# A change to a kernel

A Trainium2 kernel in raw Bass. Each change is traced through the code before it is run; then its result is given, and at the end why.

## The inputs

From the reference program:

~~~python
kernel_name = 'mk_adaln_attn_ffn_d1_seqx_r4_9a31cd'
~~~

The reference program's inputs, by name, type and shape:

~~~text
x: float32 [4, 512, 256]
cond_256: float32 [4, 64]
L0_cond_q_right: float32 [4, 64]
L0_cond_spectral_gate: float32 [1, 1, 1, 64]
L0_attn_Wq: float32 [256, 256]
L0_attn_bq: float32 [256]
L0_attn_Wk: float32 [256, 256]
L0_attn_bk: float32 [256]
L0_attn_Wv: float32 [256, 256]
L0_attn_bv: float32 [256]
L0_cond2_Wq: float32 [256, 256]
L0_cond2_Wk: float32 [256, 256]
L0_cond2_Wv: float32 [256, 256]
L0_cond2_Wo: float32 [256, 256]
L0_cond2_g1w: float32 [256, 64]
L0_cond2_g1b: float32 [256]
L0_cond2_b1w: float32 [256, 64]
L0_cond2_b1b: float32 [256]
L0_cond2_g2w: float32 [256, 64]
L0_cond2_g2b: float32 [256]
L0_cond2_b2w: float32 [256, 64]
L0_cond2_b2b: float32 [256]
L0_cond2_gate_w: float32 [1024, 256]
L0_cond2_hid_w: float32 [1024, 256]
L0_cond2_out_w: float32 [256, 1024]
L0_ffn_weight_int8: int8 [256, 256]
L0_ffn_weight_scale: float32 [256, 1]
L0_ffn_bias: float32 [256]
~~~

## The kernel

This version passes the check below. Parts that the changes do not touch are left out, as marked.

~~~python
from contextlib import ExitStack
import numpy as np
import concourse.bass as bass
from concourse import mybir
ALU = mybir.AluOpType
ACT = mybir.ActivationFunctionType
AX = mybir.AxisListType
F32 = mybir.dt.float32
F32R = mybir.dt.float32r
BF16 = mybir.dt.bfloat16
I32 = mybir.dt.int32
I8 = mybir.dt.int8
P = 128
B, T, D = 4, 512, 256
C = D // P
NT = T // P
HEADS, DH = 16, 16
HG = 4
GROUPS = HEADS // HG
HID = 1024
NF = HID // P
QD = 64
DT = 64
EPS_Q, EPS_N, EPS_S = 1e-8, 1e-6, 1e-5
MASKED = -3e38
ROUND = 1.5 * 2.0 ** 23
RSQRT_SEED = 0x5F3759DF
PARTS = 3
ROWS = DH * 6
SHIFT = 2
M_ORDER = []
# ... lines 32 to 36 left out
NM = len(M_ORDER)
M_TURN = [M_ORDER.index(("turn", g)) for g in range(GROUPS)]
STEPS = GROUPS * NT * 2
Q_AFTER_F = 2
M_BEHIND = {4: (1, 1, 1, 1, 1, 1), 5: (1, 1, 2, 1, 1, 2), 6: (1, 1, 2, 1, 1, 2), 7: (1, 1, 1, 1, 1, 1, 1, 1, 1, 1)}
PRODUCT_AT = 3
M_AHEAD = sum(sum(v) for v in M_BEHIND.values())
DOWN_LAG = 2
WARM = (14, 2, 12, 13, 4, 5, 8, 10, 12, 12, 28)
OUT_ORDER = (3, 0, 1, 2)
OUT_TILES = [(b, m, m == 1 and b != OUT_ORDER[-1]) for b in OUT_ORDER for m in range(C)]
SPREAD_AT = 1
X3_AT = (0, 3)
TURN_O = 12
X_AT = 12
STK = 16 * 6
M_AHEAD_FIRST = 27
M_PER_STEP = [2, 1, 2, 1, 2, 1, 2, 1, 2, 2, 2, 2, 3, 2, 3, 2, 2, 2, 3, 1, 1, 2, 1, 1] + [2] * 8
M_PER_STEP_FIRST = [3, 3, 3, 3, 3, 3, 4, 3, 2, 2, 2, 2, 2, 1, 2, 1, 2, 2, 2, 3, 2, 3, 2, 2] + [2] * 8
def m_bank(p, first):
    return 4 + p % (4 if first and p < M_AHEAD_FIRST else 2)
def m_schedule(first):
    at, plan = M_AHEAD_FIRST if first else M_AHEAD, []
    for t in range(STEPS):
        n = (M_PER_STEP_FIRST if first else M_PER_STEP)[t]
        plan.append(list(range(at, min(at + n, NM))))
        at = min(at + n, NM)
    return plan
def rotation_tables():
    sl = np.array([[1, -1, -1, -1], [1, 1, -1, 1], [1, 1, 1, -1], [1, -1, 1, 1]], np.float32)
    sr = np.array([[1, -1, -1, -1], [1, 1, 1, -1], [1, -1, 1, 1], [1, 1, -1, 1]], np.float32)
    conj = np.array([1, -1, -1, -1], np.float32)
    sr = sr * np.array([[conj[k ^ j] for j in range(4)] for k in range(4)], np.float32)
    return sl, sr
def build(nc, xT, rot, cst, wa, ba, bv, wq2, wo, wg, wu, wd, gbw, gbb, condT, w8, ws8, onesr, out):
    with ExitStack() as ctx:
        def sb(name, shape, dt=F32, c=ctx):
            return c.enter_context(nc.sbuf_tensor(name, shape, dt))
        def sem(name):
            return ctx.enter_context(nc.semaphore(name))
        pairs = [ctx.enter_context(nc.psum_tensor(f"banks{2 * i}{2 * i + 1}", [P, 2, 512], F32)) for i in range(4)]
        bank = [pairs[i // 2][:, i % 2, :] for i in range(8)]
# ... lines 79 to 91 left out
        gball = sb("gball", [P, B, 8])
        gb1, gb2 = sb("gb1", [P, 4]), sb("gb2", [P, 4])
        sc8 = sb("sc8", [P, 4])
        small = sb("small", [P, 80])
        xf = sb("xf", [P, C, T])
        sqr = sb("sqr", [P, 2, T])
        xh, xl = sb("xh", [P, C, T], F32R), sb("xl", [P, C, T], F32R)
        x1b, x3b = sb("x1b", [P, C, T]), sb("x3b", [P, C, T])
        vx = sb("vx", [P, NT, HEADS, 2 * DH])
        onat, oraw = sb("onat", [P, NT, D]), sb("oraw", [P, 2, T])
# ... lines 102 to 108 left out
        def scope(*tensors):
            with ExitStack() as c:
                got = [sb(*t, c=c) for t in tensors]
            return got
        h1h, h1l, h2h, h2l, sg, hf, swh, swl = scope(
            ("h1h", [P, C, T], F32R), ("h1l", [P, C, T], F32R), ("h2h", [P, C, T], F32R), ("h2l", [P, C, T], F32R),
            ("sg", [P, 2, T], F32), ("hf", [P, 2, T], F32), ("swh", [P, 3, T], F32R), ("swl", [P, 3, T], F32R))
        SL = T + 384 + 256 + 128
# ... lines 117 to 125 left out
        ctx.enter_context(nc.sbuf_tensor("region1", [P, 36 * 256], F32))
# ... lines 127 to 130 left out
        ctx.enter_context(nc.sbuf_tensor("region2", [P, 32 * 256], F32))
        (qp,) = scope(("qp", [P, 4, 3, T], BF16))
        oh, ol = scope(("oh", [P, C, T], F32R), ("ol", [P, C, T], F32R))
        q8, yt = scope(("q8", [P, B, C, T], BF16), ("yt", [P, 2, T], F32))
        ctx.enter_context(nc.sbuf_tensor("region3", [P, 12 * 256], F32))
        x1d = nc.dram_tensor("x1d", [B, P, C, T], F32).ap()
        x3d = nc.dram_tensor("x3d", [B, P, C, T], F32).ap()
        qpd = nc.dram_tensor("qpd", [C, 2, PARTS, P, T], BF16).ap()
        rowd = nc.dram_tensor("rowd", [GROUPS, SHIFT, HG * T], BF16).ap()
# ... lines 140 to 147 left out
        x1_ps, x1_ok = sem("x1_ps"), sem("x1_ok")
        nrm = [dict((n, sem(f"{n}_{k}")) for n in ("sq_ok", "sqs_ok", "sum_ps", "chain", "bc_ps", "hf_ok", "hh_ok", "hl_ok", "gb_ok")) for k in (1, 2)]
        qkv2_ps, qa_ok, r_ok, qb_ok, qc_ok, vx_ok = (sem(n) for n in ("qkv2_ps", "qa_ok", "r_ok", "qb_ok", "qc_ok", "vx_ok"))
        qp_out, stk = [sem("q_out"), sem("k_out")], [sem(f"stk{g}") for g in range(GROUPS)]
        m_ps, m_ok, nb_ok = sem("m_ps"), sem("m_ok"), sem("nb_ok")
        row_out, row_in = sem("row_out"), [sem("row_in0"), sem("row_in1")]
        st_ps, exp_ok, pv_ps, oraw_ok, ot_ps, rzo_ok, on_ok = (sem(n) for n in ("st_ps", "exp_ok", "pv_ps", "oraw_ok", "ot_ps", "rzo_ok", "on_ok"))
        of_ps, oh_ok, ol_ok, wo_ps, x2_ok = (sem(n) for n in ("of_ps", "oh_ok", "ol_ok", "wo_ps", "x2_ok"))
        g_ps, u_ps, sg_ok, hf_ok, swh_ok, swl_ok, d_ps, x3_ok, am_ok = (sem(n) for n in ("g_ps", "u_ps", "sg_ok", "hf_ok", "swh_ok", "swl_ok", "d_ps", "x3_ok", "am_ok"))
        gmax_ok, xs_ok, ra_ok, rb_ok, q8_ok, y_ps, yt_ok, y_ok = (sem(n) for n in ("gmax_ok", "xs_ok", "ra_ok", "rb_ok", "q8_ok", "y_ps", "yt_ok", "y_ok"))
        x1c_ok, y_pool = sem("x1c_ok"), sem("y_pool")
        block = ctx.enter_context(nc.Block())
        def x1_of(b):
            return x1b[:, :, :] if b == B - 1 else xr1[:, b, :, :]
        def x3_of(b):
            return x3b[:, :, :] if b == B - 1 else xr3[:, b, :, :]
        def jcols(j):
            at = sum(T - P * i for i in range(j))
            return at, at + T - P * j
        @block.sync
        def _(sp):
# ... lines 169 to 181 left out
            def row(n, g):
                sp.wait_ge(m_ok, n * NM + M_TURN[g] + 1)
                sp.dma_start(rowd[g].rearrange("s (r l) -> r s l", l=P), nb[:, g % 2, :, :]).then_inc(row_out, 16)
                sp.wait_ge(row_out, n * 16 * GROUPS + 16 * (g + 1))
                sp.dma_start(qs[ROWS:ROWS + SHIFT, HG * g:HG * (g + 1), :],
                             rowd[g].rearrange("s (h l) -> s h l", l=T)).then_inc(row_in[g % 2], 16)
            def body(old, new):
                if new is not None:
                    sp.wait_ge(x1_ok, new * 2 + 2)
                    sp.dma_start(x1d[new], x1b[:, :, :]).then_inc(x1_out, 16)
                    for ct in range(C):
                        for op in range(2):
# ... lines 194 to 197 left out
                        def stack_rows(op, g):
                            parts = qpd[ct, op].rearrange("s (d h) t -> s d h t", d=DH)[:, :, HG * (g % 2):HG * (g % 2 + 1), :]
                            stack, heads = (qs, ks)[op], slice(HG * g, HG * (g + 1))
                            if op == 0:
                                twice = parts[0:2].rearrange("s d h t -> (s d) h t").unsqueeze(0).broadcast_to([2, 2 * DH, HG, T])
                                sp.dma_start(stack[0:4 * DH, heads, :], twice).then_inc(stk[g], 16)
                            else:
                                for i in range(2):
                                    twice = parts[1 + i:2 + i].broadcast_to([2, DH, HG, T])
                                    sp.dma_start(stack[2 * DH * i:2 * DH * (i + 1), heads, :], twice).then_inc(stk[g], 16)
                            sp.dma_start(stack[4 * DH:ROWS, heads, :], parts[0:3:2]).then_inc(stk[g], 16)
                        sp.wait_ge(qp_out[0], new * 32 + 16 * ct + 16)
                        stack_rows(0, 2 * ct)
                        sp.wait_ge(qp_out[1], new * 32 + 16 * ct + 16)
                        stack_rows(1, 2 * ct)
                        stack_rows(0, 2 * ct + 1)
                        stack_rows(1, 2 * ct + 1)
                    row(new, 0)
                if new is not None:
                    row(new, 1)
                    if old is not None:
                        sp.wait_ge(x3_ok, old * 2 + 2)
                        sp.dma_start(x3d[old], x3b[:, :, :]).then_inc(x3_out, 16)
                    sp.wait_ge(nrm[0]["hh_ok"], new * 2 + 2)
                    sp.wait_ge(nrm[0]["hl_ok"], new * 2 + 2)
                    nxt = new + 1
                    sp.dma_start(xf[:, :, :], xT[nxt].rearrange("(k p) t -> p k t", p=P)).then_inc(x_in, 16)
                    row(new, 2)
                    row(new, 3)
            body(None, 0)
            with sp.Fori(0, B - 1) as i:
                body(i, i + 1)
            sp.wait_ge(pv_ps, B * STEPS)
            for b in range(B - 1):
                sp.dma_start(xr3[:, b, :, :], x3d[b]).then_inc(re_in[b], 16)
                sp.dma_start(xr1[:, b, :, :], x1d[b]).then_inc(re_in[b], 16)
            for i, (b, m, by_pool) in enumerate(OUT_TILES):
                count = sum(1 for tile in OUT_TILES[:i + 1] if tile[2] == by_pool)
                sp.wait_ge(y_pool if by_pool else y_ok, count)
                sp.dma_start(out[b, P * m:P * (m + 1), :], x1_of(b)[:, m, :]).then_inc(y_out, 16)
            sp.wait_ge(y_out, 16 * B * C)
            sp.wait_ge(x1_out, 16 * B)
            sp.wait_ge(x3_out, 16 * (B - 1))
            sp.wait_ge(x_in, 16 * (B + 1))
        @block.tensor
        def _(pe):
            def mm(o, l, r, start, stop):
                return nc.tensor.matmul(o, l, r, start=start, stop=stop)
            def mm3(o, lh, ll, rh, rl, start, stop):
                mm(o, lh, rh, start, False)
                mm(o, lh, rl, False, False)
                return mm(o, ll, rh, False, stop)
            def norm_sum(k, n, bk):
                s = nrm[k]
                pe.wait_ge(s["sqs_ok"], n + 1)
                for tt in range(NT):
                    last = mm(bank[bk][:, tt:tt + 1], sqr[:, 0, P * tt:P * (tt + 1)], onesc[:, 0:1], True, True)
                last.then_inc(s["sum_ps"], 1)
            def norm_spread(k, n, bk):
                s = nrm[k]
                pe.wait_ge(s["chain"], n * CH + CH)
                for tt in range(NT):
                    last = mm(bank[bk][:, P * tt:P * (tt + 1)], nr[:, tt:tt + 1].broadcast_to([P, P]), ident[:, :], True, True)
                last.then_inc(s["bc_ps"], 1)
            def max_entry(n, p, first):
                bk = bank[m_bank(p, first)]
                before = [i for i in range(p) if m_bank(i, first) == m_bank(p, first)]
                if before:
                    pe.wait_ge(m_ok, n * NM + before[-1] + 1)
                else:
                    pe.wait_ge(vx_ok, n * 2 + p % 2 + 1)
                kind, u = M_ORDER[p]
                if kind == "max":
                    g, c, lt = u // (HG * NT), u % (HG * NT) // NT, u % NT
                    h = HG * g + c
                    if u % (HG * NT) == 0:
                        pe.wait_ge(stk[g], n * STK + STK)
                    mm(bk[:, :], qs[0:ROWS, h, P * lt:P * (lt + 1)], ks[0:ROWS, h, :], True, True).then_inc(m_ps, 1)
                else:
                    pe.wait_ge(m_ok, n * NM + M_ORDER.index(("max", (u + 1) * HG * NT - 1)) + 1)
                    nc.tensor.transpose(bk[0:HG * NT, 0:P], nmx[:, u % 2, :], ident[:, :]).then_inc(m_ps, 1)
            def pv(n, q, between=lambda: None):
                g, mt, pair = q // 8, q % 8 // 2, q % 2
                if q % 8 == 0 and g >= 2:
                    pe.wait_ge(on_ok, n * GROUPS + g - 1)
                for j in range(2):
                    if j == 1:
                        between()
                    c = 2 * pair + j
                    last = mm(bank[6 + g % 2][32 * c:32 * c + 32, :], vx[:, mt, HG * g + c, :], p2[:, q // 2 % 4, c, :],
                              mt == 0, mt == NT - 1)
                last.then_inc(pv_ps, 1)
            def turn_o(n, g):
                pe.wait_ge(oraw_ok, n * GROUPS + g + 1)
                for lt in range(NT):
                    last = nc.tensor.transpose(bank[6 + g % 2][:, P * lt:P * (lt + 1)], oraw[:, g % 2, P * lt:P * (lt + 1)], ident[:, :])
                last.then_inc(ot_ps, 1)
            def keep_warm(n, bk):
                for _ in range(n):
                    mm(bank[bk][:, :], idle[:, 0:P], idle[:, :], True, True)
            pe.wait_ge(idle_ok, 1)
            keep_warm(WARM[0], 0)
            pe.wait_ge(su_dve, SU_MT)
            pe.wait_ge(ld_w1, 16)
            for i, (c0, c1, ct) in enumerate(W1_PIECES):
                for kt in range(C):
                    last = mm(bank[4 + i][:, 0:c1 - c0], mt_[:, kt, P * ct:P * (ct + 1)], st1[:, kt, c0:c1],
                              kt == 0, kt == C - 1)
                last.then_inc(su_pe, 1)
            pe.wait_ge(ld_misc, 16 * 6)
            def body(old, new):
                if new is not None:
                    pe.wait_ge(xh_ok, new + 1)
                    pe.wait_ge(xl_ok, new + 1)
                    if old is None:
                        pe.wait_ge(su_dve, SU_W1_QK)
                for u in range(4):
                    if old is not None and u == 1:
                        pe.wait_ge(exp_ok, old * STEPS + STEPS)
                        pv(old, STEPS - 1)
                        if new is None:
                            keep_warm(WARM[4], 4)
                    if old is not None and u == 3:
                        turn_o(old, GROUPS - 1)
                        if new is None:
                            keep_warm(WARM[5], 4)
                    if new is not None:
                        for kt in range(C):
                            last = mm3(bank[u][:, :], w1h[:, kt, P * u:P * (u + 1)], w1l[:, kt, P * u:P * (u + 1)],
                                       xh[:, kt, :], xl[:, kt, :], kt == 0, kt == C - 1)
                        last.then_inc(qkv1_ps, 1)
                if old is not None:
                    pe.wait_ge(on_ok, old * GROUPS + GROUPS)
                    for ct in range(C):
                        for lt in range(NT):
                            last = nc.tensor.transpose(bank[6 + ct][:, P * lt:P * (lt + 1)], onat[:, lt, P * ct:P * (ct + 1)], ident[:, :])
                        last.then_inc(of_ps, 1)
                if new is not None:
                    if old is None:
                        pe.wait_ge(su_dve, SU_W1)
                    for vv in range(2):
                        for j in range(2):
                            tt = 2 * vv + j
                            for kt in range(C):
                                last = mm3(bank[4 + vv][:, D * j:D * (j + 1)], xh[:, kt, P * tt:P * (tt + 1)], xl[:, kt, P * tt:P * (tt + 1)],
                                           w1h[:, kt, 2 * D:3 * D], w1l[:, kt, 2 * D:3 * D], kt == 0, kt == C - 1)
                        last.then_inc(qkv1_ps, 1)
                if new is None:
                    keep_warm(WARM[6], 4)
                if old is not None:
                    pe.wait_ge(oh_ok, old * 2 + 2)
                    pe.wait_ge(ol_ok, old * 2 + 2)
                    for m in range(C):
                        for kt in range(C):
                            last = mm3(bank[6 + m][:, :], woh[:, kt, P * m:P * (m + 1)], wol[:, kt, P * m:P * (m + 1)],
                                       oh[:, kt, :], ol[:, kt, :], kt == 0, kt == C - 1)
                        last.then_inc(wo_ps, 1)
                if new is not None:
                    pe.wait_ge(qk1l_ok, new * 4 + 4)
                    for jt in range(NT):
                        for ct in range(C):
                            last = mm3(bank[jt][:, 0:T - P * jt], q1h[:, 2 + ct, P * jt:P * (jt + 1)], q1l[:, 2 + ct, P * jt:P * (jt + 1)],
                                       q1h[:, ct, P * jt:T], q1l[:, ct, P * jt:T], ct == 0, ct == C - 1)
                        last.then_inc(lg_ps, 1)
                if new is None:
                    keep_warm(WARM[7], 4)
                if old is not None:
                    norm_sum(1, old, 6)
                if new is None:
                    keep_warm(WARM[8], 4)
                if new is not None:
                    pe.wait_ge(vt_ok, new * 2 + 2)
                    for m in range(C):
                        for kt in range(C):
                            mm3(bank[4 + m][:, :], mih[:, kt, P * m:P * (m + 1)], mil[:, kt, P * m:P * (m + 1)],
                                xh[:, kt, :], xl[:, kt, :], kt == 0, False)
                    pe.wait_ge(v1h_ok, new * 2 + 2)
                    pe.wait_ge(v1l_ok, new * 2 + 2)
                    for jt in range(NT):
                        if old is not None and jt == SPREAD_AT:
                            norm_spread(1, old, 6)
                        pe.wait_ge(ph_ok, new * NT + jt + 1)
                        pe.wait_ge(pl_ok, new * NT + jt + 1)
                        a, b = jcols(jt)
                        for m in range(C):
                            last = mm3(bank[4 + m][:, P * jt:T], v1h[:, jt, P * m:P * (m + 1)], v1l[:, jt, P * m:P * (m + 1)],
                                       ph[:, a:b], pl[:, a:b], False, jt == NT - 1)
                            if jt == NT - 1:
                                last.then_inc(x1_ps, 1)
                else:
                    norm_spread(1, old, 6)
                    keep_warm(WARM[9], 4)
                def down(f, slot, half=range(C)):
                    pe.wait_ge(swh_ok, old * NF + f + 1)
                    pe.wait_ge(swl_ok, old * NF + f + 1)
                    for m in half:
                        last = mm3(bank[6 + m][:, :], wdh[:, f, P * m:P * (m + 1)], wdl[:, f, P * m:P * (m + 1)],
                                   swh[:, f % 3, :], swl[:, f % 3, :], f == 0, f == NF - 1)
                        if m == C - 1:
                            last.then_inc(d_ps, 1)
                        m_behind(min(f + DOWN_LAG, NF - 1), slot + m)
                if old is not None:
                    if new is None or not isinstance(old, int):
                        pe.wait_ge(su_pool, SU_POOL)
                ahead = iter(range(M_AHEAD))
                def m_behind(f, slot):
                    if new is not None and old is not None and f in M_BEHIND and slot < len(M_BEHIND[f]):
                        for _ in range(M_BEHIND[f][slot]):
                            max_entry(new, next(ahead), False)
                def qk2(u):
                    op, ct = u % 2, u // 2
                    if u >= 2:
                        pe.wait_ge(r_ok, new * 4 + u - 1)
                    c0 = D * op + P * ct
                    for kt in range(C):
                        if u == 0:
                            pe.wait_ge(nrm[0]["hh_ok"], new * 2 + kt + 1)
                            pe.wait_ge(nrm[0]["hl_ok"], new * 2 + kt + 1)
                        last = mm3(bank[4 + u % 2][:, :], w2h[:, kt, c0:c0 + P], w2l[:, kt, c0:c0 + P],
                                   h1h[:, kt, :], h1l[:, kt, :], kt == 0, kt == C - 1)
                    last.then_inc(qkv2_ps, 1)
                for f in range(NF):
                    for j, (wh, wl, s) in enumerate(((wgh, wgl, g_ps), (wuh, wul, u_ps))):
                        if old is not None and f >= 2:
                            pe.wait_ge(sg_ok if j == 0 else hf_ok, old * NF + f - 1)
                        for kt in range(C):
                            if old is not None:
                                if f == 0 and j == 0:
                                    pe.wait_ge(nrm[1]["hh_ok"], old * 2 + kt + 1)
                                    pe.wait_ge(nrm[1]["hl_ok"], old * 2 + kt + 1)
                                last = mm3(bank[2 * (f % 2) + j][:, :], wh[:, kt, P * f:P * (f + 1)], wl[:, kt, P * f:P * (f + 1)],
                                           h2h[:, kt, :], h2l[:, kt, :], kt == 0, kt == C - 1)
                                if kt == C - 1:
                                    last.then_inc(s, 1)
                            m_behind(f, 2 * j + kt)
                    if f == 0 and old is None:
                        pe.wait_ge(ld_gb, 16 * 3)
                        for i in range(8):
                            last = mm(bank[7][:, 4 * i:4 * i + 4], gbwt[:, i // 2, P * (i % 2):P * (i % 2 + 1)], condt[:, :], True, True)
                        last.then_inc(su_pe, 1)
                        keep_warm(WARM[1], 6)
                    if f == 0 and new is not None:
                        norm_sum(0, new, 4)
                    if f == 0 and old is None:
                        keep_warm(WARM[2], 6)
                    if f == 1 and new is not None:
                        norm_spread(0, new, 4)
                    if f == 1 and old is None:
                        keep_warm(WARM[3], 6)
                    if f == Q_AFTER_F and new is not None:
                        if old is None:
                            pe.wait_ge(su_dve, SU_W2)
                        qk2(0)
                        qk2(1)
                    between = f == Q_AFTER_F and new is not None
                    if old is not None and f >= DOWN_LAG:
                        down(f - DOWN_LAG, 4, range(1) if between else range(C))
                    if between:
                        qk2(2)
                        qk2(3)
                        if old is not None:
                            down(f - DOWN_LAG, 4, range(1, C))
                        for vv in range(2):
                            pe.wait_ge(r_ok, new * 4 + 3 + vv)
                            for j in range(2):
                                tt = 2 * vv + j
                                for kt in range(C):
                                    last = mm3(bank[4 + vv][:, D * j:D * (j + 1)], h1h[:, kt, P * tt:P * (tt + 1)], h1l[:, kt, P * tt:P * (tt + 1)],
                                               w2h[:, kt, 2 * D:3 * D], w2l[:, kt, 2 * D:3 * D], kt == 0, kt == C - 1)
                            last.then_inc(qkv2_ps, 1)
                if old is not None:
                    down(NF - 2, 6)
                    down(NF - 1, 8)
                if new is None:
                    return
                if old is None:
                    for p in range(M_AHEAD_FIRST):
                        max_entry(new, p, True)
                if old is not None:
                    pe.wait_ge(hf_ok, old * NF + NF)
                plan = m_schedule(old is None)
                for t in range(STEPS):
                    g, mt, pair = t // 8, t % 8 // 2, t % 2
                    if t % 8 == 0:
                        pe.wait_ge(row_in[g % 2], new * 32 + 16 * (g // 2 + 1))
                    if t >= 2:
                        pe.wait_ge(exp_ok, new * STEPS + t - 1)
                    entries = iter(plan[t])
                    def one_max():
                        p = next(entries, None)
                        if p is not None:
                            max_entry(new, p, old is None)
                    for j in range(2):
                        h = HG * g + 2 * pair + j
                        last = mm(bank[2 * (t % 2) + j][:, :], ks[:, h, P * mt:P * (mt + 1)], qs[:, h, :], True, True)
                        if j == 0 and t % 2 == 1:
                            one_max()
# ... lines 495 to 497 left out
                    if t in (2, 10) and old is not None:
                        pe.wait_ge(x3_ok, old * 2 + (1 if t == 2 else 2))
                    if t >= 2:
                        pv(new, t - 2, one_max if t % 2 == 0 else lambda: None)
                    for _ in plan[t]:
                        one_max()
# ... lines 504 to 512 left out
            for i, b in enumerate(OUT_ORDER):
                pe.wait_ge(q8_ok, i + 1)
                for m in range(C):
                    for kt in range(C):
                        last = mm(bank[2 * i + m][:, :], w8b[:, kt, P * m:P * (m + 1)], q8[:, b, kt, :], kt == 0, kt == C - 1)
                    last.then_inc(y_ps, 1)
        @block.scalar
        def _(act):
            def copy(o, i):
                return nc.scalar.activation(o, i, ACT.Copy)
            act.wait_ge(x_in, 16)
            copy(xh[:, :, :], xf[:, :, :]).then_inc(xh_ok, 1)
# ... lines 525 to 533 left out
            def body(old, new):
# ... lines 535 to 541 left out
                if old is not None:
                    for ct in range(C):
                        act.wait_ge(of_ps, old * 2 + ct + 1)
                        copy(oh[:, ct, :], bank[6 + ct][:, :]).then_inc(oh_ok, 1)
                if new is not None:
                    for vv in range(2):
                        act.wait_ge(vt_ok, new * 2 + vv + 1)
                        copy(v1h[:, 2 * vv:2 * vv + 2, :], vt[:, 2 * vv:2 * vv + 2, :]).then_inc(v1h_ok, 1)
                if old is not None:
                    for m in range(C):
                        act.wait_ge(x2_ok, old * 2 + m + 1)
                        nc.scalar.activation(sqr[:, m, :], x3b[:, m, :], ACT.Square).then_inc(nrm[1]["sq_ok"], 1)
                if new is not None:
                    def scaled(jt):
                        a, b = jcols(jt)
                        act.wait_ge(rz1_ok, new * NT + jt + 1)
                        nc.scalar.activation(ph[:, a:b], pf[:, a:b], ACT.Copy, scale=rz1[:, jt:jt + 1]).then_inc(ph_ok, 1)
# ... lines 559 to 568 left out
                def norm_high(k, n, gb, high):
                    for ct in range(C):
                        act.wait_ge(nrm[k]["hf_ok"], n * 2 + ct + 1)
                        nc.scalar.activation(high[:, ct, :], xf[:, ct, :], ACT.Identity, bias=gb[:, 2 + ct:3 + ct]).then_inc(nrm[k]["hh_ok"], 1)
                if old is not None:
                    norm_high(1, old, gb2, h2h)
                if new is not None:
                    for m in range(C):
                        act.wait_ge(x1_ps, new * 2 + m + 1)
                        nc.scalar.activation(sqr[:, m, :], bank[4 + m][:, :], ACT.Square).then_inc(nrm[0]["sq_ok"], 1)
                def silu(f):
                    act.wait_ge(g_ps, old * NF + f + 1)
                    if f >= 2:
                        act.wait_ge(hf_ok, old * NF + f - 1)
                    nc.scalar.activation(sg[:, f % 2, :], bank[2 * (f % 2)][:, :], ACT.Silu).then_inc(sg_ok, 1)
                def high(f):
                    act.wait_ge(hf_ok, old * NF + f + 1)
                    if f >= 3:
                        act.wait_ge(d_ps, old * NF + f - 2)
                    copy(swh[:, f % 3, :], hf[:, f % 2, :]).then_inc(swh_ok, 1)
                for f in range(NF):
                    if f == Q_AFTER_F and new is not None:
                        norm_high(0, new, gb1, h1h)
                    if old is not None:
                        silu(f)
# ... lines 594 to 602 left out
                        def second(u):
                            act.wait_ge(r_ok, new * 4 + u + 1)
                            copy(qp[:, u, 1, :], sqr[:, u % 2, :]).then_inc(qb_ok, 1)
# ... lines 606 to 615 left out
                if new is None:
                    return
                for t in range(STEPS):
                    act.wait_ge(st_ps, new * STEPS + t + 1)
# ... lines 620 to 644 left out
        def _(dve):
            def tt(o, a, b, op):
                return nc.vector.tensor_tensor(o, a, b, op)
            def rsqrt(x, y, s, base):
                w = x.shape[1]
                nc.vector.tensor_scalar(y.bitcast(I32), x.bitcast(I32), -0.5, float(RSQRT_SEED), ALU.mult, ALU.add).then_inc(s, 1)
                at = base + 1
                for _ in range(3):
# ... lines 653 to 658 left out
                    at = at + 3
                return at
            def norm_rsqrt(k, n, bk):
                s = nrm[k]
                dve.wait_ge(s["sum_ps"], n + 1)
                nc.vector.tensor_scalar(nxs, bank[bk][:, 0:NT], 1.0 / D, EPS_N, ALU.mult, ALU.add).then_inc(s["chain"], 1)
                dve.wait_ge(s["chain"], n * CH + 1)
                rsqrt(nxs, nr, s["chain"], n * CH + 1)
            def norm_apply(k, n, bk, src, gb):
                s = nrm[k]
                if k == 0:
                    dve.wait_ge(x1_ok, n * 2 + 2)
                dve.wait_ge(s["gb_ok"], n + 1)
                dve.wait_ge(s["bc_ps"], n + 1)
                for ct in range(C):
                    nc.vector.scalar_tensor_tensor(xf[:, ct, :], src[:, ct, :], gb[:, ct:ct + 1], bank[bk][:, :],
                                                   ALU.mult, ALU.mult).then_inc(s["hf_ok"], 1)
            def norm_low(k, n, gb, high, low):
                s = nrm[k]
                for ct in range(C):
                    dve.wait_ge(s["hh_ok"], n * 2 + ct + 1)
                    nc.vector.scalar_tensor_tensor(low[:, ct, :], xf[:, ct, :], gb[:, 2 + ct:3 + ct], high[:, ct, :].bitcast(F32),
                                                   ALU.add, ALU.subtract).then_inc(s["hl_ok"], 1)
            def normalise(n, g):
                dve.wait_ge(ot_ps, n * GROUPS + g + 1)
                rzo = rzos[g % 2]
                o = bank[6 + g % 2][:, :].rearrange("p (t c e) -> p t c e", t=NT, c=HG)
                nc.vector.reciprocal(rzo.rearrange("p (t c e) -> p t c e", t=NT, e=1), o[:, :, :, DH:DH + 1]).then_inc(rzo_ok, 1)
                dve.wait_ge(rzo_ok, n * GROUPS + g + 1)
                tt(onat[:, :, HG * DH * g:HG * DH * (g + 1)].rearrange("p t (c e) -> p t c e", c=HG), o[:, :, :, 0:DH],
                   rzo.rearrange("p (t c e) -> p t c e", t=NT, e=1).broadcast_to([P, NT, HG, DH]), ALU.mult).then_inc(on_ok, 1)
            def max_entry(n, p, first):
# ... lines 691 to 693 left out
                if kind == "max":
                    i = u % (HG * NT)
                    nc.vector.tensor_reduce(nmx[:, u // (HG * NT) % 2, i:i + 1], bk[:, :], AX.X, ALU.max, negate=True).then_inc(m_ok, 1)
                else:
                    if u >= 2:
                        dve.wait_ge(row_out, n * 16 * GROUPS + 16 * (u - 1))
# ... lines 700 to 704 left out
            def done(ins):
                ins.then_inc(su_dve, 1)
                k[0] += 1
                return k[0]
            def step(ins):
                dve.wait_ge(su_dve, done(ins))
# ... lines 711 to 753 left out
            def body(old, new):
                def low1(u):
                    dve.wait_ge(qk1h_ok, new * 4 + u + 1)
                    nc.vector.scalar_tensor_tensor(q1l[:, u, :], bank[u][:, :], bqk[:, u:u + 1], q1h[:, u, :].bitcast(F32),
                                                   ALU.add, ALU.subtract).then_inc(qk1l_ok, 1)
                if new is not None:
                    if old is not None:
                        nc.vector.tensor_copy(gb1[:, :].unsqueeze(1), gball[:, bass.ds(new, 1), 0:4]).then_inc(nrm[0]["gb_ok"], 1)
                    low1(0)
                    low1(1)
                if old is not None:
                    nc.vector.tensor_copy(gb2[:, :].unsqueeze(1), gball[:, bass.ds(old, 1), 4:8]).then_inc(nrm[1]["gb_ok"], 1)
                    normalise(old, GROUPS - 1)
                if new is not None:
                    low1(2)
                    low1(3)
                if old is not None:
                    for ct in range(C):
                        dve.wait_ge(oh_ok, old * 2 + ct + 1)
                        tt(ol[:, ct, :], bank[6 + ct][:, :], oh[:, ct, :].bitcast(F32), ALU.subtract).then_inc(ol_ok, 1)
                if new is not None:
                    for vv in range(2):
# ... lines 776 to 778 left out
                if old is not None:
                    for m in range(C):
                        dve.wait_ge(wo_ps, old * 2 + m + 1)
                        tt(x3b[:, m, :], bank[6 + m][:, :], x1b[:, m, :], ALU.add).then_inc(x2_ok, 1)
                def column_max(jt):
                    dve.wait_ge(lg_ps, new * NT + jt + 1)
                    tt(bank[jt][:, 0:P], bank[jt][:, 0:P], mask[:, :], ALU.add).then_inc(masked_ok, 1)
                    dve.wait_ge(masked_ok, new * NT + jt + 1)
                    nc.vector.tensor_reduce(nm1[:, jt:jt + 1], bank[jt][:, 0:T - P * jt], AX.X, ALU.max, negate=True).then_inc(nm1_ok, 1)
                def column_sum(jt):
                    dve.wait_ge(p1_ok, new * NT + jt + 1)
                    nc.vector.reciprocal(rz1[:, jt:jt + 1], z1[:, jt:jt + 1]).then_inc(rz1_ok, 1)
                def low_p(jt):
                    a, b = jcols(jt)
                    dve.wait_ge(ph_ok, new * NT + jt + 1)
                    nc.vector.scalar_tensor_tensor(pl[:, a:b], pf[:, a:b], rz1[:, jt:jt + 1], ph[:, a:b].bitcast(F32),
                                                   ALU.mult, ALU.subtract).then_inc(pl_ok, 1)
                if new is not None:
                    column_max(0)
                if old is not None:
                    dve.wait_ge(nrm[1]["sq_ok"], old * 2 + 2)
                    tt(sqr[:, 0, :], sqr[:, 0, :], sqr[:, 1, :], ALU.add).then_inc(nrm[1]["sqs_ok"], 1)
                if new is not None:
                    column_max(1)
                    column_max(2)
                    column_sum(0)
                    column_max(3)
                    column_sum(1)
                    low_p(0)
                if old is not None:
                    norm_rsqrt(1, old, 6)
                if new is not None:
                    column_sum(2)
                    low_p(1)
                    column_sum(3)
                    low_p(2)
                    low_p(3)
                if new is None:
                    dve.wait_ge(xl_ok, B + 1)
                if old is not None:
                    norm_apply(1, old, 6, x3b, gb2)
                    norm_low(1, old, gb2, h2h, h2l)
                def product(f):
                    dve.wait_ge(sg_ok, old * NF + f + 1)
                    dve.wait_ge(u_ps, old * NF + f + 1)
                    if f >= 2:
                        dve.wait_ge(swh_ok, old * NF + f - 1)
                        dve.wait_ge(swl_ok, old * NF + f - 1)
                    tt(hf[:, f % 2, :], bank[2 * (f % 2) + 1][:, :], sg[:, f % 2, :], ALU.mult).then_inc(hf_ok, 1)
                if new is not None:
                    dve.wait_ge(nrm[0]["sq_ok"], new * 2 + 1)
                    nc.vector.tensor_copy(x1b[:, 0, :], bank[4][:, :]).then_inc(x1_ok, 1)
                    dve.wait_ge(nrm[0]["sq_ok"], new * 2 + 2)
                    tt(sqr[:, 0, :], sqr[:, 0, :], sqr[:, 1, :], ALU.add).then_inc(nrm[0]["sqs_ok"], 1)
                    nc.vector.tensor_copy(x1b[:, 1, :], bank[5][:, :]).then_inc(x1_ok, 1)
                if old is None:
                    dve.wait_ge(su_pe, 1 + len(W1_PIECES))
                    dve.wait_ge(ld_gb, 16 * 3)
                    tt(gball[:, :, :], bank[7][:, 0:32].rearrange("p (i b) -> p b i", b=B), gbbt[:, :].unsqueeze(1).broadcast_to([P, B, 8]), ALU.add).then_inc(su_dve, 1)
                    dve.wait_ge(su_dve, SU_ALL + 1)
                    nc.vector.tensor_copy(gb1[:, :], gball[:, 0, 0:4]).then_inc(nrm[0]["gb_ok"], 1)
                ahead = iter(range(M_AHEAD))
                def m_behind(f, a, b):
                    if new is not None and old is not None and f in M_BEHIND:
                        for _ in range(sum(M_BEHIND[f][a:b])):
                            max_entry(new, next(ahead), False)
                for f in range(NF):
                    m_behind(f, 0, PRODUCT_AT)
                    if old is not None:
                        product(f)
                    if f == 0 and new is not None:
                        norm_rsqrt(0, new, 4)
                    if f == 1 and new is not None:
                        norm_apply(0, new, 4, x1b, gb1)
                        norm_low(0, new, gb1, h1h, h1l)
                    if f == Q_AFTER_F and new is not None:
                        def third(u):
                            dve.wait_ge(qb_ok, new * 4 + u + 1)
                            dve.wait_ge(r_ok, new * 4 + u + 1)
                            tt(qp[:, u, 2 - 2 * (u % 2), :], sqr[:, u % 2, :], qp[:, u, 1, :], ALU.subtract).then_inc(qc_ok, 1)
                        for u in range(4):
                            dve.wait_ge(qa_ok, new * 4 + u + 1)
                            if u >= 2:
                                dve.wait_ge(qb_ok, new * 4 + u - 1)
                                dve.wait_ge(qc_ok, new * 4 + u - 1)
                            tt(sqr[:, u % 2, :], bank[4 + u % 2][:, :], qp[:, u, 2 * (u % 2), :], ALU.subtract).then_inc(r_ok, 1)
                            if u == 1:
                                third(0)
                                third(1)
                        third(2)
                        third(3)
                    m_behind(f, PRODUCT_AT, None)
                if old is None:
                    for p in range(M_AHEAD_FIRST):
                        max_entry(new, p, True)
                def down_added(m):
                    if m == 0:
                        dve.wait_ge(d_ps, old * NF + NF)
                    tt(x3b[:, m, :], bank[6 + m][:, :], x3b[:, m, :], ALU.add).then_inc(x3_ok, 1)
                def largest():
                    dve.wait_ge(x3_ok, old * 2 + 2)
                    nc.vector.tensor_reduce(acur, x3b[:, :, :], AX.XY, ALU.max, apply_absolute_value=True).then_inc(am_ok, 1)
                    dve.wait_ge(am_ok, old * 2 + 1)
                    tt(amax, amax, acur, ALU.max).then_inc(am_ok, 1)
                if new is None:
                    for m in range(C):
                        down_added(m)
                    largest()
                    return
                plan = m_schedule(old is None)
                for t in range(STEPS):
                    for p in plan[t]:
                        max_entry(new, p, old is None)
                    if old is not None and t in X3_AT:
                        down_added(X3_AT.index(t))
                    if t > TURN_O and (t - TURN_O) % 8 == 1:
                        normalise(new, (t - TURN_O) // 8)
                    if t == STEPS - 8 and old is not None:
                        largest()
                dve.wait_ge(x1_out, new * 16 + 16)
                if old is not None:
                    dve.wait_ge(x3_out, old * 16 + 16)
# ... lines 901 to 910 left out
            def scale_and_round(k):
                b = OUT_ORDER[k]
                x = x3_of(b)
                if b != B - 1:
                    dve.wait_ge(re_in[b], 32)
                nc.vector.tensor_scalar(x, x, xinv, ROUND, ALU.mult, ALU.add).then_inc(ra_ok, 1)
            def whole(k):
                dve.wait_ge(ra_ok, k + 1)
                b = OUT_ORDER[k]
                nc.vector.tensor_scalar(q8[:, b, :, :], x3_of(b), ROUND, 127.0, ALU.subtract, ALU.min).then_inc(rb_ok, 1)
            def clamp(k):
                dve.wait_ge(rb_ok, k + 1)
                b = OUT_ORDER[k]
                nc.vector.tensor_scalar(q8[:, b, :, :], q8[:, b, :, :], -128.0, None, ALU.max).then_inc(q8_ok, 1)
            def finish(i):
                b, m, _ = OUT_TILES[i]
                x1 = x1_of(b)[:, m, :]
                dve.wait_ge(x1c_ok, B * C)
                dve.wait_ge(y_ps, i + 1)
                nc.vector.scalar_tensor_tensor(x1, bank[i][:, :], rzos[0][:, m:m + 1], x1, ALU.mult, ALU.add).then_inc(y_ok, 1)
            def finish_batch(k):
                for i in range(C * k, C * (k + 1)):
                    if not OUT_TILES[i][2]:
                        finish(i)
# ... lines 935 to 944 left out
        def _(pool):
            def low(o, a, b):
                return nc.gpsimd.tensor_tensor(o, a, b, ALU.subtract)
            stage = [x3b[:, 0, :], x3b[:, 1, :]]
            chunks = []
# ... lines 950 to 955 left out
            def load(i):
                dst = stage[i % 2] if chunks[i][3] is None else stage[i % 2].rearrange("p (f o) -> p f o", o=D)
                pool.dma_start(dst, chunks[i][0]).then_inc(ld_st[i % 2], 16)
            nc.gpsimd.memset(vx[:, :, :, :], 1.0).then_inc(su_pool, 1)
# ... lines 960 to 967 left out
            def split(i):
                pool.wait_ge(ld_st[i % 2], 16 * (i // 2 + 1))
                _, wh, wl, dd = chunks[i]
                src = stage[i % 2] if dd is None else stage[i % 2].rearrange("p (f o) -> p f o", o=D)
                nc.gpsimd.tensor_scalar(wh, src, 0.0, 1.0, ALU.add, ALU.mult).then_inc(su_pool, 1)
                pool.wait_ge(su_pool, SU_POOL_W8 + 1 + 2 * i)
                low(wl, src, wh.bitcast(F32)).then_inc(su_pool, 1)
                if i + 2 < len(chunks):
                    pool.wait_ge(su_pool, SU_POOL_W8 + 2 + 2 * i)
                    load(i + 2)
# ... lines 978 to 993 left out
            def low_h(old, f):
                pool.wait_ge(swh_ok, old * NF + f + 1)
                low(swl[:, f % 3, :], hf[:, f % 2, :], swh[:, f % 3, :].bitcast(F32)).then_inc(swl_ok, 1)
# ... lines 997 to 1010 left out
CH = 11
SU_MT = 19
SU_MI = 21
# ... lines 1014 to 1016 left out
SU_ALL = 29
SU_POOL_W8 = 3
SU_POOL = SU_POOL_W8 + 2 * 12
W1_PIECES = [(c0, c1, ct) for c0, c1 in ((0, 2 * D), (2 * D, 3 * D)) for ct in range(C)]
def kernel(**inputs):
# ... lines 1022 to 1032 left out
        for kt in range(2):
# ... lines 1034 to 1045 left out
    for kt in range(2):
# ... lines 1047 to 1068 left out
    }
    nc = bacc.Bacc("TRN2", target_bir_lowering=False, num_devices=1)
    args = [nc.dram_tensor(n, a.shape, mybir.dt.from_np(a.dtype), kind="ExternalInput").ap() for n, a in arrays.items()]
    out = nc.dram_tensor("out", (B, D, T), F32, kind="ExternalOutput").ap()
    build(nc, *args, out)
    res = run_bass_kernel_spmd(nc, [arrays], core_ids=[0])
    return cc(np.asarray(res.results[0]["out"]).transpose(0, 2, 1))
~~~

## The check

Each version is built for the chip and then run in the instruction-level simulator with its race detector on. The run must end, and the outputs must be finite and agree with the reference within bounds. A version can fail by a data race, a semaphore race, a deadlock, NaN or inf, wrong values, a read of memory that it has not written, or a refusal by the build. The simulator fills memory that was never written with NaN and refuses most reads of bytes that still belong to an earlier tile. The race detector takes semaphore waits and drains, with what follows from them, as order. Queue order serves between TensorE's matmuls and transposes, except in the row-tile case below; on another engine it does not order a compute instruction's write after an earlier compute instruction's read, whatever the distance. It also counts as data races, when nothing orders them, two engines on one PSUM bank and 32-partition quadrant, reads included; two matmuls from different row tiles of one tiling mode into one bank and quadrant; and two Pool instructions in which different Q7 cores both read or both write the same 16 partitions, the cores being counted from each operand's start partition. A wait on an engine's compute instruction covers its earlier compute instructions. Most reads of SBUF or PSUM bytes last written under another tensor's name are refused, padding included.

## Change 1, to the kernel above

~~~diff
--- before.py
+++ after.py
@@ -243,10 +243,12 @@
         def _(pe):
             def mm(o, l, r, start, stop):
                 return nc.tensor.matmul(o, l, r, start=start, stop=stop)
-            def mm3(o, lh, ll, rh, rl, start, stop):
+            def mm3(o, lh, ll, rh, rl, start, stop, rl_ready=None):
                 mm(o, lh, rh, start, False)
-                mm(o, lh, rl, False, False)
-                return mm(o, ll, rh, False, stop)
+                mm(o, ll, rh, False, False)
+                if rl_ready:
+                    pe.wait_ge(*rl_ready)
+                return mm(o, lh, rl, False, stop)
             def norm_sum(k, n, bk):
                 s = nrm[k]
                 pe.wait_ge(s["sqs_ok"], n + 1)
@@ -345,12 +347,13 @@
                 if new is None:
                     keep_warm(WARM[6], 4)
                 if old is not None:
-                    pe.wait_ge(oh_ok, old * 2 + 2)
-                    pe.wait_ge(ol_ok, old * 2 + 2)
                     for m in range(C):
                         for kt in range(C):
+                            pe.wait_ge(oh_ok, old * 2 + kt + 1)
+                            if kt == 0:
+                                pe.wait_ge(ol_ok, old * 2 + m + 1)
                             last = mm3(bank[6 + m][:, :], woh[:, kt, P * m:P * (m + 1)], wol[:, kt, P * m:P * (m + 1)],
-                                       oh[:, kt, :], ol[:, kt, :], kt == 0, kt == C - 1)
+                                       oh[:, kt, :], ol[:, kt, :], kt == 0, kt == C - 1, (ol_ok, old * 2 + kt + 1))
                         last.then_inc(wo_ps, 1)
                 if new is not None:
                     pe.wait_ge(qk1l_ok, new * 4 + 4)
@@ -412,9 +415,9 @@
                     for kt in range(C):
                         if u == 0:
                             pe.wait_ge(nrm[0]["hh_ok"], new * 2 + kt + 1)
-                            pe.wait_ge(nrm[0]["hl_ok"], new * 2 + kt + 1)
                         last = mm3(bank[4 + u % 2][:, :], w2h[:, kt, c0:c0 + P], w2l[:, kt, c0:c0 + P],
-                                   h1h[:, kt, :], h1l[:, kt, :], kt == 0, kt == C - 1)
+                                   h1h[:, kt, :], h1l[:, kt, :], kt == 0, kt == C - 1,
+                                   (nrm[0]["hl_ok"], new * 2 + kt + 1) if u == 0 else None)
                     last.then_inc(qkv2_ps, 1)
                 for f in range(NF):
                     for j, (wh, wl, s) in enumerate(((wgh, wgl, g_ps), (wuh, wul, u_ps))):
@@ -424,9 +427,9 @@
                             if old is not None:
                                 if f == 0 and j == 0:
                                     pe.wait_ge(nrm[1]["hh_ok"], old * 2 + kt + 1)
-                                    pe.wait_ge(nrm[1]["hl_ok"], old * 2 + kt + 1)
                                 last = mm3(bank[2 * (f % 2) + j][:, :], wh[:, kt, P * f:P * (f + 1)], wl[:, kt, P * f:P * (f + 1)],
-                                           h2h[:, kt, :], h2l[:, kt, :], kt == 0, kt == C - 1)
+                                           h2h[:, kt, :], h2l[:, kt, :], kt == 0, kt == C - 1,
+                                           (nrm[1]["hl_ok"], old * 2 + kt + 1) if f == 0 and j == 0 else None)
                                 if kt == C - 1:
                                     last.then_inc(s, 1)
                             m_behind(f, 2 * j + kt)
@@ -441,7 +444,7 @@
                     if f == 0 and old is None:
                         keep_warm(WARM[2], 6)
                     if f == 1 and new is not None:
-                        norm_spread(0, new, 4)
+                        norm_spread(0, new, 5)
                     if f == 1 and old is None:
                         keep_warm(WARM[3], 6)
                     if f == Q_AFTER_F and new is not None:
@@ -849,7 +852,7 @@
                     if f == 0 and new is not None:
                         norm_rsqrt(0, new, 4)
                     if f == 1 and new is not None:
-                        norm_apply(0, new, 4, x1b, gb1)
+                        norm_apply(0, new, 5, x1b, gb1)
                         norm_low(0, new, gb1, h1h, h1l)
                     if f == Q_AFTER_F and new is not None:
                         def third(u):
~~~

### Trace

1. Hunks in order.
 - `mm3`: the second product becomes `mm(o, ll, rh, ...)` and the third `mm(o, lh, rl, False, stop)`. An optional wait `rl_ready` sits before the third. Every caller is touched.
 - Wo product: waits on `oh_ok` and `ol_ok` for both tiles are replaced by per-tile waits inside the loops. Banks 6 and 7, tensors `oh`, `ol`.
 - `qk2`: for u == 0 the `nrm[0]["hl_ok"]` wait moves into `mm3`. Banks 4 and 5, tensors `h1h`, `h1l`.
 - Gate product at f == 0, j == 0: the `nrm[1]["hl_ok"]` wait moves into `mm3`. Bank 0, tensors `h2h`, `h2l`.
 - PE `norm_spread(0, new, 4)` becomes bank 5.
 - DVE `norm_apply(0, new, 4, ...)` becomes bank 5.

2. `mm3` flags. The first matmul has `start`, the second has False/False, and the third has False/`stop`. With kt = 0 start is True and with kt = 1 stop is True, so each group opens once, on its first instruction. The returned instruction is the last issued, so `last.then_inc(...)` still covers all three. The Trainium skill on TensorE says matmuls start and complete in program order. A wait between the second and third leaves the group open, and no other matmul can enter between them, since the wait is in PE's own stream.
 Does any caller lack readiness of `ll` now that it is used second? qkv1 waits `xh_ok` and `xl_ok`, and `xl` as `ll` in the V product falls under the same waits. The logits wait `qk1l_ok` for all 4. The x1 product waits `v1h_ok`, `v1l_ok`, `ph_ok` and `pl_ok` before the call. `down` waits `swh_ok` and `swl_ok`. All of these pass no `rl_ready`, and all operands are awaited earlier. The sum is the same three products; only fp32 addition order differs, which is rounding size.

3. Wo product, old = 0, `oh_ok` and `ol_ok` starting at 0.
 - m = 0, kt = 0: wait oh_ok >= 1, wait ol_ok >= 1, two matmuls with `oh[:, 0]`, wait ol_ok >= 1, third with `ol[:, 0]`.
 - m = 0, kt = 1: wait oh_ok >= 2, two matmuls with `oh[:, 1]`, wait ol_ok >= 2, third with `ol[:, 1]`.
 - m = 1, kt = 0: waits 1 and 2; kt = 1: waits 2 and 2. All already met.
 Can bank 6 be overwritten while still read? Its readers are ACT `copy(oh[:, ct, :], bank[6 + ct][:, :])` and DVE `tt(ol[:, ct, :], bank[6 + ct][:, :], ...)`, ct = 0. DVE waits `oh_ok` 1 first, so ol_ok >= 1 covers both. While PE writes bank 6, ACT and DVE may read bank 7: another bank, so no collision.
 Bank 7 is first written at m = 1 and requires ol_ok >= 2, which follows DVE's read of bank 7 and, through oh_ok 2, ACT's. The line `pe.wait_ge(ol_ok, old * 2 + m + 1)` closes it. Middle trip old = 1: base 2, waits 3 and 4. Last trip old = 3: 7 and 8. These counts match two increments per batch.

4. Does `oh`/`ol` sharing bytes with `qp` expose stale data? Each read touches only a ct slice whose own increment has been awaited. `qp` is next written only after `qkv2_ps`, incremented by PE after these reads. For the consumer side, `wo_ps` for m = 0 still comes after ol_ok >= 2, so DVE's write of `x3b` sees the same state as before. Closed.

5. Deadlock in that block? ACT copies ct = 0 and 1 need only `of_ps`, already issued by PE before. DVE's `ol` writes need only `oh_ok`. DVE reaches `wo_ps` after both `ol` writes. There is no cycle.

6. Gate at f = 0, j = 0. kt = 0: wait hh_ok >= old*2 + 1, two matmuls into bank 0 with `h2h[:, 0]`, wait hl_ok >= old*2 + 1, third with `h2l[:, 0]`. kt = 1 does the same with +2. j = 1 passes None, and by then both hl values are met.
 What did the removed early wait protect besides `h2l`? Bank 0's last readers. With new present they are column-max on DVE and the ACT exponential of column 0. PE has waited `pl_ok` to new*4 + 4, and DVE's `low_p` comes after `column_sum`, which waits `p1_ok`. With new None the last readers are the attention exponentials, and PE waited `exp_ok` at old*STEPS + STEPS. Neither depends on `hl_ok`.
 Bank 6, read by DVE `norm_apply(1, old, 6, ...)`, is next written by `down(0)` at f = 2, after `swh_ok`, far downstream. With new None `keep_warm(WARM[9], 4)` writes bank 4, not 6. Closed.

7. Spread in bank 5, PE side. The statistics of `norm_sum(0, new, 4)` stay in bank 4, and `norm_rsqrt(0, new, 4)` still reads bank 4: a match. Bank 5 held the x1 product m = 1. Its readers are ACT `activation(sqr[:, m, :], bank[4 + m][:, :], ACT.Square)` and DVE `tensor_copy(x1b[:, 1, :], bank[5][:, :])`.
 That copy is issued after the `sqs_ok` add, so `sqs_ok` alone would not cover it. `norm_spread` waits `pe.wait_ge(s["chain"], n * CH + CH)`. The chain is 1 for `nxs`, 1 for the seed, and 3 rounds of 3: 11 = CH. It is issued on DVE at f = 0, after the copy, and a wait on a DVE instruction covers its earlier ones. ACT's second square is covered because DVE waited `sq_ok` at new*2 + 2 before the copy. So bank 5 is free at f = 1.
 The interior of `rsqrt` is partly left out; its count is consistent with `at + 3` per round.

8. Does anything on PE write bank 5 between the spread and the read? After the spread come `keep_warm(WARM[3], 6)` and the f = 2 gate and up products in banks 0 and 1. `M_BEHIND` starts at f = 4. The next write of banks 4/5 is `qk2`.

9. `qk2(0)`, new = 0: wait hh_ok >= 1, then two matmuls write bank 4. At that moment DVE may be running `norm_apply` ct = 1, since ACT's `norm_high` ct = 0 needs only hf_ok 1. Is that a collision? DVE reads bank 5 there, PE writes bank 4: different banks, which is what the move achieves. Had both stayed on bank 4 this would collide.
 Other readers of bank 4: DVE `nxs` read, covered by the chain wait; the x1 copy and ACT square, covered by `sqs_ok`.

10. `qk2(1)` writes bank 5, with no wait of its own (u < 2). Is DVE's ct = 1 read of bank 5 finished? PE at `qk2(0)` kt = 1 waited hh_ok >= new*2 + 2. ACT increments that after hf_ok >= new*2 + 2, incremented by the ct = 1 `norm_apply`. PE also waited hl_ok >= new*2 + 2, issued later on DVE. Both precede `qk2(1)` in PE's stream, so it is ordered. Middle trip new = 2: base 4, waits 5 and 6, the same chain. `h1l` for u = 1..3 is covered by the same hl wait.

11. Hang check around f = 2: PE waits hh_ok; ACT's `norm_high(0, ...)` sits before `silu(2)` and needs hf_ok; DVE's `norm_apply` at f = 1 needs `bc_ps`, already issued by PE at f = 1. `norm_low` needs hh_ok only. No cycle. Each of these semaphores has one incrementing engine in order, so no wait can be met by a different increment.

12. Weighing. No fault was found. The riskiest new access is the `qk2(0)` write of bank 4 while DVE may still be in `norm_apply`; `norm_apply(0, new, 5, x1b, gb1)` closes it, and the hh_ok wait at kt = 1 closes bank 5 for `qk2(1)`. The reordered additions differ only by rounding. The forecast is that the version passes.

Verdict before the run: it passes the check (chance of passing: 93 in 100).

### Result

The version passed the check.

## Why change 1 passed

A near version failed with a data race:

~~~text
PsumBankConflict: PSUM bank conflict (core 0): PE WRITE(banks45) and the earlier DVE READ(banks45) both use PSUM bank 4, partitions 0-31, and nothing orders them: the earlier instruction is DVE instruction #70 and engine PE is only synchronized with DVE instructions through #69.
[cut]
~~~

From that version to this one:

~~~diff
--- before.py
+++ after.py
@@ -445,5 +445,5 @@
                         keep_warm(WARM[2], 6)
                     if f == 1 and new is not None:
-                        norm_spread(0, new, 4)
+                        norm_spread(0, new, 5)
                     if f == 1 and old is None:
                         keep_warm(WARM[3], 6)
@@ -853,5 +853,5 @@
                         norm_rsqrt(0, new, 4)
                     if f == 1 and new is not None:
-                        norm_apply(0, new, 4, x1b, gb1)
+                        norm_apply(0, new, 5, x1b, gb1)
                         norm_low(0, new, gb1, h1h, h1l)
                     if f == Q_AFTER_F and new is not None:
~~~

The easiest place to break is `qk2(0)`, which writes `bank[4]`. Its early `hl_ok` wait moved behind two matmuls, so those two now wait only for `hh_ok` at `new * 2 + kt + 1`. At kt = 0, ACT grants that after the first `norm_apply` multiply, while DVE may still be in the second, reading the spread bank. The old `hl_ok` wait covered both multiplies, because `norm_low` is issued after them on DVE.

`norm_apply(0, new, 5, x1b, gb1)`, with `norm_spread(0, new, 5)`, puts that read in bank 5, away from the write. Bank 5 is written next by `qk2(1)`, after the kt = 1 waits for `hh_ok` and `hl_ok`, so both multiplies are finished.

The near version differs only in those two lines, with 4 for 5. Its message reports a PE write and a DVE read of bank 4, with PE synchronized only through #69. Likely #69 and #70 are the ct = 0 and ct = 1 multiplies; the message does not name them. The deciding rule, two engines on one PSUM bank and quadrant with nothing ordering them, comes from the message and the check. The Trainium skill's PSUM page calls it a real hardware error on trn2. Not run: the near version on a chip.

The trace in hindsight. The forecast was right. Step 9 decided it: it found the open ct = 1 read and foretold the collision on bank 4, which the near run shows; step 10 closed bank 5.

Step 2 is false in "with kt = 1 stop is True": the `mih` product passes `kt == 0, False`, the `v1h` product stops at `jt == NT - 1`, and `down` at `f == NF - 1`. Its "with kt = 0 start is True" is false for two callers as well: the `v1h` product passes `False` for start, and `down` passes `f == 0`. Its conclusion that each group opens once stands.

Step 4 (the next `qp` write), step 6 (the column exponential on ACT) and step 7 (three increments per `rsqrt` round) rested on left-out lines. The pass agrees with them under the simulator only.

To carry over. When a semaphore wait is moved later past some matmuls, list which other reads it also ordered, above all another engine's reads of the PSUM bank those matmuls write, and check that a remaining wait or a different bank covers each.
